# A change to a kernel

A Trainium2 kernel in raw Bass. Each change is traced through the code before it is run; then its result is given, and at the end why.

## The inputs

From the reference program:

~~~python
kernel_name = 'mk_sandwich_d2_jaxref_r4_3179f4'
~~~

The reference program's inputs, by name, type and shape:

~~~text
L0_attn_x: float32 [2, 1024, 1024]
L0_attn_Win: float32 [128, 1024]
L0_attn_bin: float32 [128]
L0_attn_ln1_w: float32 [4, 128]
L0_attn_ln1_b: float32 [4, 128]
L0_attn_phz_re: float32 [4, 128]
L0_attn_phz_im: float32 [4, 128]
L0_attn_lc_re: float32 [4, 128]
L0_attn_lc_im: float32 [4, 128]
L0_attn_sc_lin: float32 [4, 128]
L0_attn_ln2_w: float32 [4, 128]
L0_attn_ln2_b: float32 [4, 128]
L0_attn_W1: float32 [4, 512, 128]
L0_attn_b1: float32 [4, 512]
L0_attn_W2: float32 [4, 128, 512]
L0_attn_b2: float32 [4, 128]
L0_attn_lnl_w: float32 [128]
L0_attn_lnl_b: float32 [128]
L0_attn_Wout: float32 [1024, 128]
L0_attn_bout: float32 [1024]
L0_ffn_w1q: float32 [2752, 256]
L0_ffn_a1: float32 [2, 1024]
L0_ffn_b1: float32 [2752, 2]
L0_ffn_w3q: float32 [2752, 256]
L0_ffn_a3: float32 [2, 1024]
L0_ffn_b3: float32 [2752, 2]
L0_ffn_w2q: float32 [1024, 688]
L0_ffn_a2: float32 [2, 2752]
L0_ffn_b2: float32 [1024, 2]
L1_attn_Wq: float32 [1024, 1024]
L1_attn_Wkv: float32 [1024, 512]
L1_attn_Wo: float32 [1024, 1024]
L1_attn_bo: float32 [1024]
L1_ffn_W_org: float32 [1024, 1024]
L1_ffn_lora_down: float32 [8, 1024, 64]
L1_ffn_lora_up: float32 [8, 64, 1024]
L1_ffn_lora_keys: float32 [8, 128]
L1_ffn_Wq: float32 [128, 1024]
~~~

## The kernel

This version passes the check below. Parts that the changes do not touch are left out, as marked.

~~~python
from contextlib import ExitStack
import numpy as np
import concourse.bass as bass
from concourse import mybir
F32 = mybir.dt.float32
F32R = mybir.dt.float32r
ACT = mybir.ActivationFunctionType
ALU = mybir.AluOpType
AX = mybir.AxisListType.X
MUL, ADD, SUB = ALU.mult, ALU.add, ALU.subtract
NT = 16
D = 1024
# ... lines 13 to 21 left out
class Sig:
    def __init__(self, k, name, by=1, of=None, n=0):
        self.s = of.s if of else k.ctx.enter_context(k.nc.semaphore("s_" + name))
        self.by, self.n = by, n + (of.n if of else 0)
    def __call__(self, n):
        return self.s, (self.n + n) * self.by
# ... lines 28 to 39 left out
class K:
    def __init__(self, nc, ctx, io, out):
# ... lines 42 to 51 left out
        self.cst_in = Sig(self, "cst_in", 16)
        self.mh = Sig(self, "mh")
        self.mine = {e: Own(Sig(self, "own_" + e)) for e in ("act", "dve")}
        self.bar = Sig(self, "bar")
# ... lines 56 to 59 left out
        self.ldx = [Sig(self, f"ldx{i}", 16) for i in range(4)]
        self.stx = [Sig(self, f"stx{i}", 16) for i in range(4)]
        self.sty = [Sig(self, f"sty{i}", 16) for i in range(4)]
# ... lines 63 to 66 left out
    def sigs(self, pre, names):
        return [Sig(self, pre + n) for n in names.split()]
    def bank(self, b, n=1):
        return self.PS[:, 512 * b:512 * (b + n)]
# ... lines 71 to 166 left out
def load_bias(e, own, bias, ones, buf, loaded, sig):
# ... lines 168 to 174 left out
    e.tensor_tensor(bias[32:33, :], buf[32:33, :], bias[32:33, :].bitcast(F32), SUB).then_inc(sig.s, 1)
class StageA:
    def __init__(self, k, x_src, x_dst, xn_dst):
# ... lines 178 to 201 left out
        self.ldw = {n: Sig(k, "a_ld" + n, 16) for n in ("vec", "win", "rest", "bout")}
# ... lines 203 to 215 left out
    def plan(self):
# ... lines 217 to 220 left out
        for q in range(4):
            s = []
            for l in range(4):
# ... lines 224 to 229 left out
                for m in range(4):
                    s.append(("act", .65, "hid", 4 * l + m))
                    if m < 2:
                        s.append(("pe", .85, "up", 4 * l + m + 2))
                s += [("pe", 3.4, "down", l), ("dve", .6, "add", l)]
            steps.append(s + ln(8))
# ... lines 236 to 240 left out
        while any(at[q] < len(steps[q]) for q in range(4)):
# ... lines 242 to 254 left out
            self.order[e].append((name, q, i))
# ... lines 256 to 455 left out
    def dve(self, e):
# ... lines 457 to 463 left out
        e.tensor_tensor(self.win_l[:, :, :], self.xin[3][:, :].rearrange("p (c n) -> p c n", c=8),
                        self.win_h[:, :, :].bitcast(F32), SUB).then_inc(self.winl.s, 1)
        for i in range(NT + 2):
# ... lines 467 to 478 left out
            if i >= 2:
# ... lines 480 to 483 left out
                e.tensor_tensor(xl[:, :, cols], k.bank(2 * (t % 2), 2).rearrange("p (c n) -> p c n", c=8),
                                xh[:, :, cols].bitcast(F32), SUB).then_inc(self.xl.s, 1)
# ... lines 486 to 500 left out
    def phasors(self, e, own):
# ... lines 502 to 521 left out
        own(e.tensor_tensor(i1, t1, t2, SUB))
# ... lines 523 to 530 left out
    def dve_tab_all(self, e, own, level):
# ... lines 532 to 543 left out
        own(e.tensor_tensor(self.cosT[:, :, n:2 * n], T[2], T[0], SUB))
        own(e.tensor_tensor(self.sinT[:, :, n:2 * n], T[3], T[1], ADD))
        self.square(e, own, cn, sn)
    def square(self, e, own, cn, sn):
# ... lines 548 to 552 left out
        own(e.tensor_tensor(self.sm[:, 12, :], e2, e3, SUB))
# ... lines 554 to 558 left out
    def dve_tab(self, e, own, which):
# ... lines 560 to 564 left out
        for l in ls:
            own(e.scalar_tensor_tensor(out=self.cosT[:, l, n:2 * n], in0=self.cosT[:, l, 0:n], scalar=cn[:, l:l + 1],
                                       in1=self.tmp[:, l % 2, 0, 0:n], op0=MUL, op1=SUB))
# ... lines 568 to 639 left out
class StageB:
    def __init__(self, k, x_src, xn_src, x_dst, xn_dst):
# ... lines 642 to 666 left out
        self.ldn = [Sig(k, f"b_ldn{i}", 16) for i in range(2)]
        self.ldw = Sig(k, "b_ldw", 16)
        (self.zero_s, self.whi_s, self.wlo_s, self.tr_s, self.xt_s, self.fold_s, self.usb_s, self.xsum_s, self.xhi_s,
         self.xlo_s, self.low_s, self.lowc_s, self.lowd_s, self.up_s, self.silu_s, self.gate_s, self.g4_s, self.g1_s,
         self.ghi_s, self.glo_s, self.lora_s, self.u2c_s, self.sel2_s, self.s2hi_s, self.s2lo_s, self.down_s) = k.sigs(
            "b_", "zero whi wlo tr xt fold usb xsum xhi xlo low lowc lowd up silu gate g4 g1 ghi glo lora u2c sel2 "
# ... lines 673 to 959 left out
    def dve_piece(self, e, p):
# ... lines 961 to 964 left out
        e.tensor_tensor(lo, src, hi.bitcast(F32), SUB).then_inc(self.wlo_s.s, 1)
    def dve_prep(self, e, own, n, j):
        t, par = 2 * n + j // 3, n % 2
        if j == 6:
            o3 = self.k.bank(5).rearrange("p (v n) -> p v n", v=2)
            e.wait_ge(*self.lowc_s(n + 1))
            e.tensor_tensor(self.ux[64:96, par, :, :], o3[64:96], self.ur[64:96, :, :].bitcast(F32), SUB
                            ).then_inc(self.lowd_s.s, 1)
        elif j % 3 == 2:
# ... lines 974 to 986 left out
            e.tensor_tensor(self.xsl[:, par, :, cols], xs, self.xsh[:, par, :, cols].bitcast(F32), SUB
# ... lines 988 to 992 left out
    def dve_fold(self, e, n, r):
# ... lines 994 to 1005 left out
        e.tensor_tensor(self.gfl[0:rows, r, :], gf, self.gfh[0:rows, r, :].bitcast(F32), SUB).then_inc(self.glo_s.s, 1)
    def dve_s2(self, e, n):
        e.wait_ge(*self.s2hi_s(n + 1))
        e.tensor_tensor(self.gfl[64:96, 5, :], self.k.bank(5)[64:96, 0:256], self.gfh[64:96, 5, :].bitcast(F32), SUB
# ... lines 1010 to 1046 left out
                if s == 8 and n > 0:
                    T.dve_x_nm(e, 2 * n - 1)
                if 4 <= s <= 10 and n < 7:
                    self.dve_prep(e, own, n + 1, s - 4)
        self.dve_fold(e, 7, 5)
        self.dve_s2(e, 7)
        self.dve_down(e, own, 14, y)
        e.wait_ge(*self.down_s(16))
        T.dve_y(e, own, 15, y)
        T.dve_x(e, own, 14)
        T.dve_y_nm(e, 15)
        T.add(e, 15)
        T.dve_x_nm(e, 14)
        T.dve_x(e, own, 15)
        T.dve_x_nm(e, 15)
    def dve_down(self, e, own, t, y):
        T = self.tail
        e.wait_ge(*self.down_s(t + 1))
        T.dve_y(e, own, t, y)
        T.dve_y_nm(e, t)
        T.add(e, t)
    def pool(self, e):
        T = self.tail
        for t in range(NT):
            T.pool_y(e, t)
            if t < 14:
                T.pool_x(e, t)
        T.pool_x(e, 14)
        T.pool_x(e, 15)
ROUNDS = [(kt, max(128 * kt, 512 * half), 512 * half + 512) for half in range(2) for kt in range(4 * half + 4)]
MAXES = [(t, s, min(128 * t + 128, s + 512)) for t in range(8) for s in range(0, 128 * t + 128, 512)]
SCALE = float(1.0 / 32 ** 0.5)
SLOTS = [(r, g) for r in range(12) for g in range(4)]
HEADS = (0, 2, 4, 6, 1, 3, 5, 7)
LEAD = 12
def q_slots(first, step0, second, step1):
    return [first + step0 * n for n in range(8)] + [second + step1 * n for n in range(8)]
def q_job(o):
    return o, q_slots(48 * o - 112, 2, 48 * o - 94, 2), (48 * o - 95, 48 * o - 73)
JOBS = [("K0", None, None), ("K1", None, None), (0, None, None), (1, None, None), (2, None, None)]
JOBS += [q_job(3), q_job(4), q_job(5), (6, q_slots(172, 2, 188, 2), (194, 204)),
         ("K2", q_slots(208, 1, 217, 1), (217, 226)), (7, q_slots(230, 1, 239, 1), (241, 248)), q_job(8), q_job(9), q_job(10),
         ("K3", q_slots(405, 1, 414, 1), (414, 423)), (11, q_slots(427, 1, 436, 2), (436, 452)), q_job(12), q_job(13),
         q_job(14), q_job(15)]
JOB = {job[0]: n for n, job in enumerate(JOBS)}
RELOAD = [239 + 3 * n for n in range(8)] + [263 + 3 * n for n in range(8)]
class StageC:
    def __init__(self, k, xn_src):
        self.k, self.xn_src = k, xn_src
        nc = k.nc
        with ExitStack() as ctx:
            def sb(name, shape, dt=F32):
                return ctx.enter_context(nc.sbuf_tensor("c_" + name, shape, dt))
            self.xth, self.xtl = sb("xth", [128, 8, 1024], F32R), sb("xtl", [128, 8, 1024], F32R)
            self.K4, self.Q4 = sb("K4", [128, 8, 1024], F32R), sb("Q4", [128, 12, 1024], F32R)
            self.V = sb("V", [128, 8, 2, 8, 32])
            self.qh, self.ql = sb("qh", [128, 2, 512], F32R), sb("ql", [128, 512], F32R)
            self.wh, self.wl = sb("wh", [128, 8, 128], F32R), sb("wl", [128, 8, 128], F32R)
            self.mT = [sb(f"mT{i}", [32, 128], F32R) for i in range(2)]
            self.cH, self.cS = sb("cH", [128, 1024]), sb("cS", [128, 1024])
            self.raw = sb("raw", [128, 8, 128])
            with ExitStack() as early:
                self.x1l = early.enter_context(nc.sbuf_tensor("c_x1l", [128, 4, 1024], F32R))
                xin = [early.enter_context(nc.sbuf_tensor(f"c_xin{i}", [128, 1024], F32)) for i in range(2)]
                self.wh2, self.wl2 = (early.enter_context(nc.sbuf_tensor(f"c_w{i}2", [128, 8, 128], F32R)) for i in "hl")
            self.P, self.S = sb("P", [128, 3, 4, 512]), sb("S", [128, 4, 512])
        self.maskw = k.maskw
        self.mc = k.cmat[:, 0:64].rearrange("p (i g t) -> p i g t", i=2, g=4)
        self.rs = k.cmat[:, 64:80]
        self.xin = [xin[0][:, :], xin[1][:, :], self.cH[:, :], self.cS[:, :]]
        self.x1h, self.x1m = self.Q4[:, 0:8, :], self.Q4[:, 8:12, :]
        self.raws = {1: self.V[:, 6:8, :, :, :].rearrange("p a b g d -> p (a b g d)").rearrange("p (c n) -> p c n", c=8)}
        self.wvh = [self.K4[:, 4 * q, :].rearrange("p (c n) -> p c n", c=4) for q in range(2)]
        self.wvl = [self.K4[:, 4 * q + 2, :].rearrange("p (c n) -> p c n", c=4) for q in range(2)]
        self.x1_d = nc.dram_tensor("x1_d", (2, 128, 8, 1024), F32, kind="Internal").ap()
        (self.given_s, self.xtr_s, self.xhi_s, self.xlo_s, self.vmm_s, self.vcp_s, self.qmm_s, self.qhi_s, self.qlo_s,
         self.whi_s, self.wlo_s, self.amax_s, self.mx_s, self.mtr_s, self.mtc_s, self.score_s, self.exp_s, self.diag_s,
         self.psum_s, self.pv_s, self.sum_s, self.evv_s, self.evs_s, self.rec_s, self.mul_s) = k.sigs(
            "c_", "given xtr xhi xlo vmm vcp qmm qhi qlo whi wlo amax mx mtr mtc score exp diag psum pv sum evv evs rec mul")
        self.x0 = [k.used["x"][i] + k.extra[i] for i in range(4)]
# ... lines 1127 to 1134 stand in the diff
        self.tables()
    def tables(self):
        self.step_at, self.evac_at, self.place_at, self.split_at = {}, {}, {}, {}
        for n, (what, slots, place) in enumerate(JOBS):
            if slots:
                for q, S in enumerate(slots):
                    self.step_at[S] = (n, q)
                self.evac_at[slots[7] + 1], self.evac_at[slots[15] + 1] = (n, 0), (n, 1)
                self.place_at[place[0]], self.place_at[place[1]] = (n, 0), (n, 1)
                self.split_at[slots[15] + 2] = n + 1
        turns = [(0, a) for a in range(48)] + [(0, 48)] + [(1, a) for a in range(LEAD)]
        for o in range(16):
            for s in range(48):
                A = 48 * o + s + 48 + LEAD
                if A < 768:
# ... lines 1150 to 1157 stand in the diff
    def turn_bank(self, o, a):
        return self.k.bank((3, 4, 6)[self.turn[o, a] % 3])
    def ldx(self, i, n):
        s = self.k.ldx[i]
        return s(self.x0[i] + n)
    def weight(self, n):
        io = self.k.io
        if n < 2:
            return io["wv"][:, 128 * n:128 * n + 128]
        what = JOBS[n - 1][0]
        if n == 2 or what in ("K2", "K3"):
            b = 0 if n == 2 else 1
            return io["wk"][:, 128 * b:128 * b + 128]
        j = HEADS[what % 8]
        return io["wq"][:, 128 * j:128 * j + 128]
    @staticmethod
    def piece_of(n):
        return 2 if n < 2 else n + 1
    @staticmethod
    def job_bank(n, part):
# ... lines 1178 to 1188 stand in the diff
    def sp_w(self, e, n):
        if n < len(JOBS) + 1:
            if n > 1:
                e.wait_ge(*self.wlo_s(1 if n == 2 else n))
            e.dma_start(self.raws.get(n, self.raw[:, :, :]), self.weight(n).rearrange("(c p) n -> p c n", p=128)).then_inc(self.wld[n % 2].s, 16)
    def sp_x(self, e, u):
        t = (u + 8) % 16
        if u >= 4:
            e.wait_ge(*self.xtr_s(u - 3))
        e.dma_start(self.xin[u % 4], self.xn_src[128 * t:128 * t + 128, :]).then_inc(self.k.ldx[u % 4].s, 16)
    def sp_place(self, e, n, part):
        what = JOBS[n][0]
        c = slice(512 * part, 512 * part + 512)
        e.wait_ge(*self.qlo_s(2 * n + part + 1))
        if what in ("K0", "K1", "K2", "K3"):
            first = (1, 0, 0, 1)[int(what[1])]
            if what == "K1":
                e.wait_ge(*self.given_s(3))
            elif what != "K0":
                e.wait_ge(*self.score_s(192 if what == "K2" else 384))
# ... lines 1209 to 1216 stand in the diff
            e.wait_ge(*self.x1st(16))
        if o >= 3:
            e.wait_ge(*self.score_s(48 * (o - 2)))
# ... lines 1220 to 1227 stand in the diff
            e.wait_ge(*self.score_s(48 * (o - 2)))
        q = 4 * (o % 3)
        e.dma_start(self.Q4[96:97, q:q + 4, :].bitcast(F32).rearrange("a q (t n) -> a (q t) n", n=128),
                    self.mT[o % 2][:, :].bitcast(F32)).then_inc(self.mrow[o % 2].s, 16)
    def sp_finish(self, e, E, step):
        k, den, c = self.k, self.den[E % 2], slice(512 * (E % 2), 512 * (E % 2) + 512)
        sums, recs = k.sum_d[4 * E:4 * E + 4, :], k.rec_d[4 * E:4 * E + 4, :]
        n = 7 * (E // 2)
        if step == 0:
            e.wait_ge(*self.evs_s(E + 1))
            e.dma_start(sums, self.cS[0:128:32, c]).then_inc(den.s, 16)
        elif step == 1:
            e.wait_ge(*den(n + 1))
            if E > 0:
                e.wait_ge(*self.den[1 - E % 2](7 * ((E - 1) // 2) + 3))
            e.dma_start(self.rs[:, :], sums.rearrange("a (x y) -> (a x) y", y=16)).then_inc(den.s, 16)
        elif step == 2:
            e.wait_ge(*self.rec_s(E + 1))
            e.dma_start(recs.rearrange("a (x y) -> (a x) y", y=16), self.rs[:, :]).then_inc(den.s, 16)
        elif step == 3:
            e.wait_ge(*den(n + 3))
            for q in range(4):
                e.dma_start(self.cS[32 * q:32 * q + 32, c], recs[q, :].partition_broadcast(32)).then_inc(den.s, 16)
        else:
            b, j = E // 16, HEADS[E % 16 // 2]
# ... lines 1253 to 1259 stand in the diff
    def sp(self, e):
        self.sp_x(e, 0)
        self.sp_w(e, 0)
        self.sp_w(e, 1)
        for u in range(1, 4):
            self.sp_x(e, u)
        self.sp_w(e, 2)
        for u in range(4, 16):
            self.sp_x(e, u)
            if u == 11:
                self.sp_w(e, 3)
            if u >= 14:
                self.sp_place(e, 0, u - 14)
        self.sp_w(e, 4)
        for part in range(2):
            self.sp_place(e, 1, part)
        for n in (2, 3):
            for part in range(2):
                self.sp_place(e, n, part)
            self.sp_w(e, n + 3)
        self.sp_place(e, 4, 0)
        self.sp_mrow(e, 0)
        self.sp_place(e, 4, 1)
        self.sp_w(e, 7)
        for o in range(16):
            for s in range(48):
                S = 48 * o + s
                for step in range(5):
                    E = self.finish_at(S, step)
                    if E is not None:
                        self.sp_finish(e, E, step)
                if S in self.place_at:
                    self.sp_place(e, *self.place_at[S])
                if S in self.split_at:
                    self.sp_w(e, self.split_at[S] + 2)
                if s == 40 and o < 15:
                    self.sp_mrow(e, o + 1)
        self.sp_finish(e, 30, 4)
        for step in range(5):
            self.sp_finish(e, 31, step)
        for i in range(2):
            e.wait_ge(*self.ctx[i](16))
    def pe_x(self, e, u):
        k, bk = self.k, 2 * (u % 2)
        e.wait_ge(*self.ldx(u % 4, u // 4 + 1))
        if u >= 2:
            e.wait_ge(*self.xlo_s(u - 1))
        for c in range(8):
            m = e.transpose(k.PS[:, 512 * bk + 128 * c:512 * bk + 128 * c + 128], self.xin[u % 4][:, 128 * c:128 * c + 128],
                            k.ident)
        m.then_inc(self.xtr_s.s, 1)
    def x_of(self, early, c, cols):
        if early:
            return self.x1h[:, c, cols], (self.x1m if c < 4 else self.x1l)[:, c % 4, cols]
        return self.xth[:, c, cols], self.xtl[:, c, cols]
    def pe_v(self, e, u):
        o = self.k.bank(4 + u % 2)[:, 0:256]
        cols = slice(128 * (u % 8), 128 * (u % 8) + 128)
        e.wait_ge(*self.xlo_s(u + 1))
        if u == 0:
            e.wait_ge(*self.wlo_s(2))
        if u >= 2:
            e.wait_ge(*self.vcp_s(u - 1))
        for c in range(8):
            h, l = self.x_of(u < 8, c, cols)
            wh, wl = self.wvh[c // 4][:, c % 4, :], self.wvl[c // 4][:, c % 4, :]
            e.matmul(o, h, wh, start=c == 0, stop=False)
            e.matmul(o, h, wl, start=False, stop=False)
            m = e.matmul(o, l, wh, start=False, stop=c == 7)
        m.then_inc(self.vmm_s.s, 1)
    def pe_job(self, e, n, q):
        what, slots, _ = JOBS[n]
        part, c = q // 8, q % 8
        if c == 0:
            if part == 0:
                e.wait_ge(*self.wlo_s(self.piece_of(n) + 1))
            if what == 8:
                e.wait_ge(*self.x1ld[part](8))
            if slots:
                e.wait_ge(*self.qlo_s(2 * n + part))
            elif n > 0:
                e.wait_ge(*self.qlo_s(2 * n + part - 1))
            if n == 1 and part == 0:
                e.wait_ge(*self.vcp_s(16))
        cols = slice(512 * part, 512 * part + 512)
        o = self.k.bank(self.job_bank(n, part))
        h, l = self.x_of(what == "K0", c, cols)
        wh, wl = self.w(self.piece_of(n))
        e.matmul(o, wh[:, c, :], h, start=c == 0, stop=False)
        e.matmul(o, wh[:, c, :], l, start=False, stop=False)
        m = e.matmul(o, wl[:, c, :], h, start=False, stop=c == 7)
        if c == 7:
            m.then_inc(self.qmm_s.s, 1)
    def pe_turn(self, e, o, a):
        n = self.turn[o, a]
        if n >= 3:
            o2, a2 = self.turns[n - 3]
            if a2 >= 49:
                e.wait_ge(*self.evs_s(2 * o2 + (1 if a2 == 49 else 0)))
            else:
                e.wait_ge(*(self.mtc_s(o2 + 1) if a2 == 48 else self.mx_s(48 * o2 + a2 + 1)))
# ... lines 1361 to 1370 stand in the diff
    def pe_mrow(self, e, o):
        e.wait_ge(*self.mx_s(48 * o + 48))
        bank = self.pe_turn(e, o, 48)
        e.transpose(bank[0:32, 0:128], self.mc[:, o % 2, :, :].rearrange("p g t -> p (g t)"), self.k.ident
                    ).then_inc(self.mtr_s.s, 1)
    def pe_score(self, e, o, r, g):
        kt, lo, hi = ROUNDS[r]
        i = 48 * o + 4 * r + g
        if r == 0 and g == 0:
            e.wait_ge(*self.mrow[o % 2](o // 2 + 1))
        if i >= 3:
            e.wait_ge(*self.exp_s(i - 2))
        e.matmul(self.k.bank(i % 3)[:, 0:hi - lo], self.K4[0:97, HEADS[o % 8], 128 * kt:128 * kt + 128],
                 self.Q4[0:97, 4 * (o % 3) + g, lo:hi], start=True, stop=True).then_inc(self.score_s.s, 1)
    def pe_pv(self, e, o, r):
        k, (kt, lo, hi) = self.k, ROUNDS[r]
        half = lo // 512
        E = 2 * o + half
        e.wait_ge(*self.exp_s(48 * o + 4 * r + 4))
        if lo == 128 * kt:
            e.wait_ge(*self.diag_s(8 * o + kt + 1))
        if kt == 0 and E > 0:
            e.wait_ge(*self.evv_s(E))
        P = self.P[:, (12 * o + r) % 3, :, :]
        for g in range(4):
            m = e.matmul(k.bank(5)[32 * g:32 * g + 32, lo - 512 * half:512], self.V[:, kt, o // 8, HEADS[o % 8], :],
                         P[:, g, 0:hi - lo], start=kt == 0, stop=kt == 4 * half + 3, skip_group_check=True)
        m.then_inc(self.pv_s.s, 1)
    @staticmethod
    def sum_turn(E):
        return (E // 2, 49) if E % 2 == 0 else (E // 2 + 1, 50)
    def pe_sum(self, e, E):
        k = self.k
        e.wait_ge(*self.psum_s(self.adds(E // 2, (3, 11)[E % 2])))
        bank = self.pe_turn(e, *self.sum_turn(E))
        for g in range(4):
            m = e.matmul(bank[32 * g:32 * g + 32, :], k.ones[:, 0:32], self.S[:, g, :], start=True, stop=True,
                         skip_group_check=True)
        m.then_inc(self.sum_s.s, 1)
    def pe(self, e):
        for u in range(18):
            if u < 16:
                self.pe_x(e, u)
            if u > 1:
                self.pe_v(e, u - 2)
            if u in (10, 11):
                for q in range(8):
                    self.pe_job(e, 0, 8 * (u - 10) + q)
        for n in (1, 2):
            for q in range(16):
                self.pe_job(e, n, q)
        ahead = [(0, a) for a in range(48)] + [(1, a) for a in range(LEAD)]
        for q in range(32):
            self.pe_job(e, 3 + q // 16, q % 16)
            for o, a in ahead[max(0, 5 * (q - 8) // 2):max(0, 5 * (q - 7) // 2)]:
                self.pe_amax(e, o, a)
                if a == 47:
                    self.pe_mrow(e, 0)
        for o in range(16):
            for s, (r, g) in enumerate(SLOTS):
                S = 48 * o + s
                self.pe_score(e, o, r, g)
                A = S + 48 + LEAD
                if A < 768:
                    self.pe_amax(e, A // 48, A % 48)
                if s == 38 and o < 15:
# ... lines 1437 to 1448 stand in the diff
        if n < len(JOBS) + 1:
            e.wait_ge(*self.wld[n % 2](n // 2 + 1))
            if n < 2:
                raw = self.raws.get(n, self.raw[:, :, :])
                for q in range(2):
                    m = e.copy(self.wvh[q][:, :, 128 * n:128 * n + 128], raw[:, 4 * q:4 * q + 4, :])
                m.then_inc(self.whi_s.s, 1)
                return
            if n >= 4:
                e.wait_ge(*self.qmm_s(2 * n - 4 if n < 7 else 2 * n - 2))
            e.copy(self.w(n)[0][:, :, :], self.raw[:, :, :]).then_inc(self.whi_s.s, 1)
    def act_x(self, e, u):
        cols = slice(128 * (u % 8), 128 * (u % 8) + 128)
        e.wait_ge(*self.xtr_s(u + 1))
        e.copy((self.x1h if u < 8 else self.xth)[:, :, cols], self.k.bank(2 * (u % 2), 2).rearrange("p (c n) -> p c n", c=8)
               ).then_inc(self.xhi_s.s, 1)
    def act_v(self, e, u):
        e.wait_ge(*self.vmm_s(u + 1))
        src = self.k.bank(4 + u % 2)[:, 0:256]
        e.copy(self.V[:, u % 8, :, (u // 8 + 1) % 2:8:2, :], src.rearrange("p (b g d) -> p b g d", b=2, g=4)
               ).then_inc(self.vcp_s.s, 1)
# ... lines 1470 to 1477 stand in the diff
        if o >= 2:
            e.wait_ge(*self.mrow[o % 2](o // 2))
        e.copy(self.mT[o % 2][:, :], self.turn_bank(o, 48)[0:32, 0:128]).then_inc(self.mtc_s.s, 1)
    def act_x1(self, e, n):
        part, q, low = n // 8, n // 2 % 4, n % 2
        c = slice(512 * part, 512 * part + 512)
        e.wait_ge(*self.xlo_s(4 * part + 4))
        x = (self.x1m if q < 2 else self.x1l)[:, 2 * q % 4:2 * q % 4 + 2, c] if low else self.x1h[:, 2 * q:2 * q + 2, c]
        e.dma_start(self.x1_d[low, :, 2 * q:2 * q + 2, c], x.bitcast(F32)).then_inc(self.x1st.s, 16)
    def act_reload(self, e, n):
        part, q, low = n // 8, n // 2 % 4, n % 2
        c = slice(512 * part, 512 * part + 512)
        e.wait_ge(*self.qmm_s(2 * JOB[7] + part + 1))
        e.dma_start((self.xtl if low else self.xth)[:, 2 * q:2 * q + 2, c].bitcast(F32), self.x1_d[low, :, 2 * q:2 * q + 2, c]
                    ).then_inc(self.x1ld[part].s, 16)
    def act_exp(self, e, o, r, g):
        kt, lo, hi = ROUNDS[r]
        i, R = 48 * o + 4 * r + g, 12 * o + r
        e.wait_ge(*self.score_s(i + 1))
        if g == 0 and R >= 3:
            e.wait_ge(*self.pv_s(R - 2))
            e.wait_ge(*self.psum_s(self.adds(*divmod(R - 3, 12))))
        e.activation(self.P[:, R % 3, g, 0:hi - lo], self.k.bank(i % 3)[:, 0:hi - lo], ACT.Exp, scale=SCALE).then_inc(self.exp_s.s, 1)
    def act_evac(self, e, E, sums):
        c = slice(512 * (E % 2), 512 * (E % 2) + 512)
        if sums:
            e.wait_ge(*self.sum_s(E + 1))
            if E >= 2:
                e.wait_ge(*self.mul_s(E - 1))
            e.copy(self.cS[:, c], self.turn_bank(*self.sum_turn(E))).then_inc(self.evs_s.s, 1)
            return
        e.wait_ge(*self.pv_s(12 * (E // 2) + (4, 12)[E % 2]))
        if E >= 2:
            e.wait_ge(*self.ctx[E % 2](E // 2))
        e.copy(self.cH[:, c], self.k.bank(5)).then_inc(self.evv_s.s, 1)
    def act(self, e):
        for u in range(19):
            if u < 16:
                self.act_x(e, u)
            if u == 0:
                self.act_w(e, 0)
                self.act_w(e, 1)
            if u in (6, 12):
                self.act_w(e, 2 if u == 6 else 3)
            if u >= 3:
                self.act_v(e, u - 3)
            if u in (12, 13):
                self.act_job(e, 0, u - 12)
            if 6 <= u < 14:
                self.act_x1(e, 2 * u - 12)
                self.act_x1(e, 2 * u - 11)
        for n in range(1, 5):
            for part in range(2):
                self.act_job(e, n, part)
                if n == 4 and part == 0:
                    self.act_mrow(e, 0)
            if n < 4:
                self.act_w(e, n + 3)
# ... lines 1536 to 1550 stand in the diff
                    self.act_w(e, self.split_at[S] + 1)
                if S in RELOAD:
                    self.act_reload(e, RELOAD.index(S))
                if s == 39 and o < 15:
                    self.act_mrow(e, o + 1)
        for sums in range(2):
            self.act_evac(e, 31, sums)
    def dve_w(self, e, n):
        if n < len(JOBS) + 1:
            e.wait_ge(*self.whi_s(n + 1))
            if n < 2:
                c = slice(128 * n, 128 * n + 128)
                raw = self.raws.get(n, self.raw[:, :, :])
                for q in range(2):
                    m = e.tensor_tensor(self.wvl[q][:, :, c], raw[:, 4 * q:4 * q + 4, :], self.wvh[q][:, :, c].bitcast(F32), SUB)
                m.then_inc(self.wlo_s.s, 1)
                return
            wh, wl = self.w(n)
            e.tensor_tensor(wl[:, :, :], self.raw[:, :, :], wh[:, :, :].bitcast(F32), SUB).then_inc(self.wlo_s.s, 1)
    def dve_x(self, e, u):
        cols = slice(128 * (u % 8), 128 * (u % 8) + 128)
        src = self.k.bank(2 * (u % 2), 2).rearrange("p (c n) -> p c n", c=8)
        e.wait_ge(*self.xhi_s(u + 1))
        if u < 8:
            e.tensor_tensor(self.x1m[:, :, cols], src[:, 0:4, :], self.x1h[:, 0:4, cols].bitcast(F32), SUB)
            e.tensor_tensor(self.x1l[:, :, cols], src[:, 4:8, :], self.x1h[:, 4:8, cols].bitcast(F32), SUB).then_inc(self.xlo_s.s, 1)
        else:
# ... lines 1578 to 1587 stand in the diff
        n = hi - lo
        m, r = self.mc[:, o % 2, g, t:t + 1], self.turn_bank(o, a)[:, 0:n]
        e.wait_ge(*self.amax_s(48 * o + a + 1))
        if a == 0 and o >= 2:
            e.wait_ge(*self.mtr_s(o - 1))
        if hi < 128 * t + 128:
            e.tensor_reduce(m, r, AX, ALU.max).then_inc(self.mx_s.s, 1)
            return
        if lo > 0:
            e.wait_ge(*self.mx_s(48 * o + a))
        e.tensor_tensor_reduce(out=r, in0=r, in1=self.maskw[:, 512 - n:512], scale=1.0, scalar=m if lo > 0 else -3.0e38,
                               op0=ADD, op1=ALU.max, accum_out=m).then_inc(self.mx_s.s, 1)
    def dve_rec(self, e, E):
        e.wait_ge(*self.den[E % 2](7 * (E // 2) + 2))
        e.reciprocal(self.rs[:, :], self.rs[:, :]).then_inc(self.rec_s.s, 1)
    def dve(self, e):
        k = self.k
        for u in range(16):
            self.dve_x(e, u)
            if u == 0:
                self.dve_w(e, 0)
                self.dve_w(e, 1)
                e.memset(self.maskw[:, 0:384], 0.0).then_inc(self.given_s.s, 1)
            if u in (6, 12):
                self.dve_w(e, 2 if u == 6 else 3)
            if u in (12, 13):
                self.dve_job(e, 0, u - 12)
        e.wait_ge(*self.vmm_s(16))
        e.memset(self.K4[96:97, 0:8:2, :].bitcast(F32), -1.0).then_inc(self.given_s.s, 1)
        e.memset(self.K4[96:97, 1:8:2, :].bitcast(F32), -1.0).then_inc(self.given_s.s, 1)
        e.wait_ge(*self.given_s(3))
        for n in (1, 2):
            for part in range(2):
                self.dve_job(e, n, part)
            self.dve_w(e, n + 3)
        ahead = [(0, a) for a in range(48)] + [(1, a) for a in range(LEAD)]
        for q in range(32):
            for o, a in ahead[max(0, 5 * (q - 8) // 2):max(0, 5 * (q - 7) // 2)]:
                self.dve_amax(e, o, a)
            if q % 8 == 7:
                self.dve_job(e, 3 + q // 16, q % 16 // 8)
            if q == 15:
                self.dve_w(e, 6)
        for o in range(16):
            for s in range(48):
                S = 48 * o + s
                A = S + 48 + LEAD
                if A < 768:
                    self.dve_amax(e, A // 48, A % 48)
                if S in self.evac_at:
                    self.dve_job(e, *self.evac_at[S])
                if S in self.split_at:
                    self.dve_w(e, self.split_at[S] + 1)
                E = self.finish_at(S, 2)
                if E is not None:
                    self.dve_rec(e, E)
        self.dve_rec(e, 31)
    def pool_mul(self, e, E):
        c = slice(512 * (E % 2), 512 * (E % 2) + 512)
        e.wait_ge(*self.den[E % 2](7 * (E // 2) + 7))
        e.tensor_tensor(self.cH[:, c], self.cH[:, c], self.cS[:, c], MUL).then_inc(self.mul_s.s, 1)
    def pool(self, e):
        S, adds = self.S, 0
        for o in range(16):
            for r, (kt, lo, hi) in enumerate(ROUNDS):
                P, E = self.P[:, (12 * o + r) % 3, :, :], 2 * o + r // 4 - r // 8
                n, at = hi - lo, lo - 512 * (lo // 512)
                e.wait_ge(*self.exp_s(48 * o + 4 * r + 4))
                if lo == 128 * kt:
                    e.affine_select(out=P[:, :, 0:128], in_=P[:, :, 0:128], compare_op=ALU.is_ge, fill=0.0, base=0,
                                    pattern=[[0, 4], [1, 128]], channel_multiplier=-1).then_inc(self.diag_s.s, 1)
                if kt == 0:
                    continue
                if r == 8 and o > 0:
                    self.pool_mul(e, 2 * o - 1)
                if r == 11:
                    self.pool_mul(e, 2 * o)
                before = S
                if kt == 1:
                    before = self.P[:, (12 * o + r - 1) % 3, :, :]
# ... lines 1668 to 1673 left out
                elif at > 0:
                    e.tensor_copy(S[:, :, 0:at], before[:, :, 0:at])
                e.tensor_tensor(S[:, :, at:512], before[:, :, at:512], P[:, :, 0:n], ADD).then_inc(self.psum_s.s, 1)
                adds += 1
        self.pool_mul(e, 31)
class StageO:
    def __init__(self, k, x_src, x_dst, xn_dst):
# ... lines 1681 to 1695 left out
        self.ldw = [Sig(k, f"o_ldw{i}", 16) for i in range(4)]
        self.ldi = [Sig(k, f"o_ldi{i}", 16) for i in range(3)]
        self.ldb, k.ldd = Sig(k, "o_ldb", 16), Sig(k, "o_ldd", 16)
# ... lines 1699 to 1781 left out
    def dve(self, e):
# ... lines 1783 to 1785 left out
        for c in range(8):
            e.wait_ge(*self.whi(c + 1))
            e.tensor_tensor(self.wl[:, c, :], self.stg[c][:, :], self.wh[:, c, :].bitcast(F32), SUB).then_inc(self.wlo.s, 1)
        for i in range(1, NT + 6):
# ... lines 1790 to 1799 left out
            if i - 1 < NT:
# ... lines 1801 to 1803 left out
                e.tensor_tensor(l[:, :, :], self.inr[t % 3][:, :].rearrange("p (c n) -> p c n", c=8), h[:, :, :].bitcast(F32), SUB
# ... lines 1805 to 1811 left out
class StageD:
    def __init__(self, k, old, x_src, xn_src, x_dst):
        self.k, self.xn_src = k, xn_src
        nc = k.nc
        with ExitStack() as ctx:
# ... lines 1817 to 1826 left out
            self.xT.append((sb("h1", [128, 8, 128], F32R), sb("l1", [128, 8, 128], F32R)))
        self.wos = [self.wo, self.yr[0], self.yr[1]]
        self.ldo = [Sig(k, "d_ldo", 16, old.ldw[i], 2) for i in range(3)]
        self.ldi = [Sig(k, "d_ldi", 16, old.ldi[i], (6, 5)[i]) for i in range(2)]
        (self.cd, self.cp, self.ca, self.ups, self.eff, self.sum, self.tr) = k.sigs(
            "d_", "cd cp ca ups eff sum tr")
        self.whi, self.wlo = Sig(k, "d_whi", 1, old.whi, 8), Sig(k, "d_wlo", 1, old.wlo, 8)
        self.xhi, self.xlo, self.out = (Sig(k, "d_out", 1, s, NT) for s in (old.xhi, old.xlo, old.out))
# ... lines 1835 to 1983 left out
    def dve_chunk(self, e, c):
# ... lines 1985 to 1991 left out
        e.tensor_tensor(l[:, c % 8, :], wo, h[:, c % 8, :].bitcast(F32), SUB).then_inc(self.wlo.s, 1)
    def dve(self, e):
# ... lines 1994 to 2005 left out
        for i in range(1, NT + 4):
# ... lines 2007 to 2014 left out
            if i - 1 < NT:
# ... lines 2016 to 2018 left out
                e.tensor_tensor(l[:, :, :], k.bank(0, 2).rearrange("p (c n) -> p c n", c=8), h[:, :, :].bitcast(F32), SUB
# ... lines 2020 to 2023 left out
def program(nc, io, out):
    with ExitStack() as ctx:
# ... lines 2026 to 2028 left out
        stages.append(StageD(k, stages[3], s[4], s[5], out))
# ... lines 2030 to 2124 left out
~~~

## The check

Each version is built for the chip and then run in the instruction-level simulator with its race detector on. The run must end, and the outputs must be finite and agree with the reference within bounds. A version can fail by a data race, a semaphore race, a deadlock, NaN or inf, wrong values, a read of memory that it has not written, or a refusal by the build. The simulator fills memory that was never written with NaN and refuses most reads of bytes that still belong to an earlier tile. The race detector takes semaphore waits and drains, with what follows from them, as order. Queue order serves between TensorE's matmuls and transposes, except in the row-tile case below; on another engine it does not order a compute instruction's write after an earlier compute instruction's read, whatever the distance. It also counts as data races, when nothing orders them, two engines on one PSUM bank and 32-partition quadrant, reads included; two matmuls from different row tiles of one tiling mode into one bank and quadrant; and two Pool instructions in which different Q7 cores both read or both write the same 16 partitions, the cores being counted from each operand's start partition. A wait on an engine's compute instruction covers its earlier compute instructions. Most reads of SBUF or PSUM bytes last written under another tensor's name are refused, padding included.

## Change 1, to the kernel above

~~~diff
--- before.py
+++ after.py
@@ -1127,8 +1127,7 @@
         for i in range(4):
             k.extra[i] += 4
         self.wld = [Sig(k, f"c_wld{i}", 16) for i in range(2)]
-        self.placed = [Sig(k, f"c_placed{g}", 16) for g in range(4)]
-        self.k4 = Sig(k, "c_k4", 16)
+        self.placed, self.k4 = ([Sig(k, f"c_{n}{part}", 16) for part in range(2)] for n in ("placed", "k4"))
         self.mrow = [Sig(k, f"c_mrow{i}", 16) for i in range(2)]
         self.den, self.ctx = [Sig(k, f"c_den{i}", 16) for i in range(2)], [Sig(k, f"c_ctx{i}", 16) for i in range(2)]
         self.x1st, self.x1ld = Sig(k, "c_x1st", 16), [Sig(k, f"c_x1ld{i}", 16) for i in range(2)]
@@ -1150,8 +1149,8 @@
                     turns.append((A // 48, A % 48))
                 if s == 38 and o < 15:
                     turns.append((o + 1, 48))
-                if s == 7 and o > 0 or s == 23:
-                    turns.append((o, 49 if s == 23 else 50))
+                if s == 9 and o > 0 or s == 25:
+                    turns.append((o, 49 if s == 25 else 50))
         turns.append((16, 50))
         self.turn = {t: n for n, t in enumerate(turns)}
         self.turns = turns
@@ -1178,11 +1177,13 @@
         return 7 if JOBS[n][1] else 5 + 2 * part if n else 6 + part
     def w(self, n):
         return (self.wh2, self.wl2) if n in (3, 5) else (self.wh, self.wl)
+    def low(self, n, part):
+        return self.cH[:, 512:1024].bitcast(F32R) if 1 <= n < 5 and part else self.ql[:, :]
     def done(self, n, part):
         what = JOBS[n][0]
         if what in ("K0", "K1", "K2", "K3"):
-            return [self.k4(24 * int(what[1]) + 12 * part + 12)]
-        return [self.placed[g](6 * what + 3 * part + 3) for g in range(4)]
+            return self.k4[part](12 * int(what[1]) + 12)
+        return self.placed[part](12 * what + 12)
     @staticmethod
     def adds(o, r):
         return 10 * o + (max(r, 1) if r < 4 else max(r, 5) - 1)
@@ -1209,8 +1210,8 @@
                 e.wait_ge(*self.amax_s(192 if what == "K2" else 384))
             for g in range(4):
                 j, s = 2 * g + first, slice(32 * g, 32 * g + 32)
-                for r, q in ((0, self.qh[s, part, :]), (32, self.qh[s, part, :]), (64, self.ql[s, :])):
-                    e.dma_start(self.K4[r:r + 32, j, c].bitcast(F32), q.bitcast(F32)).then_inc(self.k4.s, 16)
+                for r, q in ((0, self.qh[s, part, :]), (32, self.qh[s, part, :]), (64, self.low(n, part)[s, :])):
+                    e.dma_start(self.K4[r:r + 32, j, c].bitcast(F32), q.bitcast(F32)).then_inc(self.k4[part].s, 16)
             return
         o = what
         if o == 0:
@@ -1220,8 +1221,8 @@
             e.wait_ge(*self.amax_s(48 * (o - 2)))
         for g in range(4):
             q, s = 4 * (o % 3) + g, slice(32 * g, 32 * g + 32)
-            for r, x in ((0, self.qh[s, part, :]), (32, self.ql[s, :]), (64, self.qh[s, part, :])):
-                e.dma_start(self.Q4[r:r + 32, q, c].bitcast(F32), x.bitcast(F32)).then_inc(self.placed[g].s, 16)
+            for r, x in ((0, self.qh[s, part, :]), (32, self.low(n, part)[s, :]), (64, self.qh[s, part, :])):
+                e.dma_start(self.Q4[r:r + 32, q, c].bitcast(F32), x.bitcast(F32)).then_inc(self.placed[part].s, 16)
     def sp_mrow(self, e, o):
         e.wait_ge(*self.mtc_s(o + 1))
         if o >= 3:
@@ -1253,7 +1254,7 @@
             e.wait_ge(*self.mul_s(E + 1))
             e.dma_start(k.ctxT[128 * j:128 * j + 128, 1024 * b + c.start:1024 * b + c.stop], self.cH[:, c]
                         ).then_inc(self.ctx[E % 2].s, 16)
-    FINISH = (10, 13, 17, 20, 35)
+    FINISH = (11, 14, 18, 21, 37)
     def finish_at(self, S, step):
         o, s = divmod(S - self.FINISH[step], 48)
         return 2 * o - 1 if s == 0 and o > 0 else 2 * o if s == 16 and o >= 0 else None
@@ -1361,10 +1362,11 @@
         return self.turn_bank(o, a)
     def pe_amax(self, e, o, a):
         g, (t, lo, hi) = a // 12, MAXES[a % 12]
-        if a % 12 == 0:
-            e.wait_ge(*self.placed[g](6 * (o + 1)))
-        if a == 0 and o in (0, 8, 12):
-            e.wait_ge(*self.k4({0: 48, 8: 72, 12: 96}[o]))
+        for part in range(2):
+            if a == 0:
+                e.wait_ge(*self.placed[part](12 * o + 12))
+            if a == 0 and o in (0, 8, 12):
+                e.wait_ge(*self.k4[part]({0: 24, 8: 36, 12: 48}[o]))
         bank = self.pe_turn(e, o, a)
         e.matmul(bank[:, 0:hi - lo], self.Q4[0:96, 4 * (o % 3) + g, 128 * t:128 * t + 128],
                  self.K4[0:96, HEADS[o % 8], lo:hi], start=True, stop=True).then_inc(self.amax_s.s, 1)
@@ -1437,12 +1439,13 @@
                     self.pe_mrow(e, o + 1)
                 if S in self.step_at:
                     self.pe_job(e, *self.step_at[S])
-                if g == 3 and S > 3:
-                    self.pe_pv(e, *divmod(S // 4 - 1, 12))
-                if s == 7 and o > 0:
+                if g == 1 and S > 8:
+                    self.pe_pv(e, *divmod(S // 4 - 2, 12))
+                if s == 9 and o > 0:
                     self.pe_sum(e, 2 * o - 1)
-                if s == 23:
+                if s == 25:
                     self.pe_sum(e, 2 * o)
+        self.pe_pv(e, 15, 10)
         self.pe_pv(e, 15, 11)
         self.pe_sum(e, 31)
     def act_w(self, e, n):
@@ -1470,8 +1473,7 @@
     def act_job(self, e, n, part):
         e.wait_ge(*self.qmm_s(2 * n + part + 1))
         if n > 0:
-            for w in self.done(n - 1, part):
-                e.wait_ge(*w)
+            e.wait_ge(*self.done(n - 1, part))
         e.copy(self.qh[:, part, :], self.k.bank(self.job_bank(n, part))).then_inc(self.qhi_s.s, 1)
     def act_mrow(self, e, o):
         e.wait_ge(*self.mtr_s(o + 1))
@@ -1536,15 +1538,15 @@
         for o in range(16):
             for s, (r, g) in enumerate(SLOTS):
                 S = 48 * o + s
+                if s == 10 and o > 0:
+                    self.act_evac(e, 2 * o - 1, 1)
+                if s == 26:
+                    self.act_evac(e, 2 * o, 1)
                 self.act_exp(e, o, r, g)
-                if s == 4 and o > 0:
+                if s == 6 and o > 0:
                     self.act_evac(e, 2 * o - 1, 0)
-                if s == 9 and o > 0:
-                    self.act_evac(e, 2 * o - 1, 1)
-                if s == 20:
+                if s == 22:
                     self.act_evac(e, 2 * o, 0)
-                if s == 25:
-                    self.act_evac(e, 2 * o, 1)
                 if S in self.evac_at:
                     self.act_job(e, *self.evac_at[S])
                 if S in self.split_at:
@@ -1578,10 +1580,11 @@
             e.tensor_tensor(self.xtl[:, :, cols], src, self.xth[:, :, cols].bitcast(F32), SUB).then_inc(self.xlo_s.s, 1)
     def dve_job(self, e, n, part):
         e.wait_ge(*self.qhi_s(2 * n + part + 1))
-        if n + part > 0:
-            for w in self.done(n - 1 + part, 1 - part):
-                e.wait_ge(*w)
-        e.tensor_tensor(self.ql[:, :], self.k.bank(self.job_bank(n, part)), self.qh[:, part, :].bitcast(F32), SUB
+        before = [(0, 0)] if (n, part) == (0, 1) else [(0, 1)] if (n, part) == (1, 0) else \
+            [(n - 1, part)] if 2 <= n < 5 or (n, part) == (5, 0) else [(n - 1 + part, 1 - part)] if n >= 5 else []
+        for m in before:
+            e.wait_ge(*self.done(*m))
+        e.tensor_tensor(self.low(n, part), self.k.bank(self.job_bank(n, part)), self.qh[:, part, :].bitcast(F32), SUB
                         ).then_inc(self.qlo_s.s, 1)
     def dve_amax(self, e, o, a):
         g, (t, lo, hi) = a // 12, MAXES[a % 12]
~~~

### Trace

1. Hunks in order.
 - `__init__`: four `placed[g]` and one `k4` become `placed[part]` and `k4[part]`.
 - `tables`: sum turns move from s=7/23 to 9/25.
 - New `low(n, part)`: `cH[:, 512:1024]` for jobs 1–4, part 1, else `ql`. `done` returns one pair.
 - `sp_place`: source and semaphore of the K4 and Q4 DMAs.
 - `FINISH`: (11, 14, 18, 21, 37).
 - `pe_amax`: placement waits only at a=0, for both parts.
 - `pe`: PV at g=1, two rounds back; sums at 9/25; a further `pe_pv` at the tail.
 - `act_job`: one wait. `act`: sum evacuations at 10/26 before the exp, PV evacuations at 6/22 after it.
 - `dve_job`: new list `before`.

2. Construction. The generator yields two lists, unpacked into two names; it runs inside a method, so `k` is visible. Names are c_placed0/1 and c_k40/1, four semaphores against five. `done` returns a (semaphore, value) pair and every caller stars it: `e.wait_ge(*self.done(*m))`.

3. Counts. One (job, part) issues 4 groups × 3 = 12 DMAs. K0 and K1 give `k4[part]` 24, K2 36, K3 48, matching `{0: 24, 8: 36, 12: 48}`. Job o gives `placed[part]` 12·o+12, which `pe_amax` asks for.
Can later DMAs of the same part fill an earlier count? The DMAs of (n, part) follow `qlo_s(2 * n + part + 1)`, which follows `qhi`, which follows ACT's wait on `done(n-1, part)`. For successive o this is the same semaphore at its full value. Around K2 the chain runs through job 6 and back to job 7, with ACT having waited on each. The Trainium skill's DMA page says that only the full increment means landed data; every wait here is for a full batch, and the next batch on its semaphore is issued only after ACT has waited for that full batch. Closed.

4. Groups. Waits for groups 1–3 at a=12, 24, 36 are gone, but a=0 now waits for all 12 DMAs of both parts. Does that come too early for SP? For o=3, amax (3,0) issues at S=84 and the places are at 49 and 71. For o=6: 228 against 204; o=7: 276 against 248; K2: 324 against 226; K3: 516 against 423. In the prologue, (0,0) issues at q=8 of the 32 and needs job 2, whose matmuls are earlier on PE. (1,0) is index 48, at q=27 (slice 47:50), and needs job 3; SP places (3,1) before (4,0) and `sp_mrow(0)`. No cycle.

5. `ql` reuse. Writers are (0,0), (0,1), (1,0), (2,0), (3,0), (4,0), (5,0), (5,1), (6,0) and so on. Waits: (0,1) on (0,0); (1,0) on (0,1); (2,0) to (4,0) on the part 0 before; (5,0) on (4,0); (5,1) on `done(5, 0)`; (6,0) on `done(5, 1)`. Each names the last reader of the buffer.

6. The cH half. Writers are (1,1) to (4,1); (2,1) to (4,1) wait on `done(n-1, 1)`. (1,1) has an empty list: who touched cH before? `xin[2]` is cH, last loaded for u=14 and read by the transposes that raise `xtr_s` to 15. ACT's `act_x(14)` waits for 15 and raises `xhi`; DVE's `dve_x(14)` waits on that before the job. Closed for both the load and the read.
Who overwrites it next? `act_evac(1, 0)` at o=1, s=6 copies bank 5 into `cH[:, 512:1024]` after `pv_s(12)`. The last placement reading it is (4,1), o=2, count 36 on `placed[1]`. PE waits for 36 at amax (2,0), S=96−60=36, and issues PV round 11 at S=53. The evacuation is therefore behind the DMA through PE. E=0 uses only columns 0–511. The operand is `[128,512]` in SBUF, F32 bitcast to F32R of equal size, written and read under cH's own name.

7. PV schedule. `g == 1 and S > 8` starts at S=9 with round 0 and ends at S=765 with 191−2=189, (15,9); then (15,10) and (15,11), 192 in all. Does bank 5 still hold job 4 part 0 when round 0 writes without an `evv` wait? DVE's `dve_job(4, 0)` is at q=23, its amax 47 at q=27; `pe_mrow(0)` waits for `mx_s(48)`, so PE is past that read. Later, E=2o−1 ends at s=5 and is evacuated at s=6; round 12o comes at s=9 and waits `evv_s(2o)`. The even half ends at s=21, evacuation at 22, next start at 25.

8. P ring. `act_exp` at round R waits for `pv_s(R - 2)`, meaning round R−3, which PE issues at slot 4(R−3+2)+1 = 4R−3, before score 4R. For r=2 at s=8 this is the round issued at s=5. One slot of three stays free for the exp. No cycle.

9. Sums. The table order of turns is amax, mrow, sum at 9/25; PE's loop has the same order, so banks and `pe_turn` indices agree. ACT evacuates at s=10, before exp 10; PE's sum at s=9 needs score 9, hence exp through index 6, already issued. It also needs psum 10·o, the last add of o−1, which needs `pool_mul(2o-2)`, den count 7, SP step 3 at S=48(o−1)+37. That is earlier.
The S buffer's wait stands in lines left out of `pool`. Supposing r=1 waits for the sum at s=9, the first exp needing that add is r=3 at s=12; for r=5 it is r=7 (`adds(o, 4)`=4) at s=28, after the sum at 25 and the evacuation at 26. Both close.

10. Finish. Odd E: steps at s=11, 14, 18, 21, 37; even E: 27, 30, 34, 37 and 5 of the next o. At s=37 SP runs step 3 of 2o, then step 4 of 2o−1, which needs `mul_s(2o)`: Pool at r=8, needing exp count 36, independent of later SP work. ctx for E=2o−2 is issued at s=5, before the evacuation of 2o at s=22; for 2o−3 at s=37 of o−1, before s=6. cS: E at s=10/26 waits `mul_s(E - 1)`, pool work of the previous o. At the end E=30 has steps 747, 750, 754, 757, and 773 falls past 767, supplied by `sp_finish(e, 30, 4)`; E=29's step 4 is at 757, inside the loop.

11. ACT order. For each E the PV evacuation (6/22) precedes the sum evacuation (10/26), so SP's wait on `evs_s` covers cH before Pool multiplies. `act_job` at n=1–4 waits its own part of the previous job, so `qh[part]` is free.

12. Weighing. No fault was found. The riskiest new access is the cH half as job scratch: its entry is closed by `e.wait_ge(*self.xhi_s(u + 1))` and its exit by PE's `placed[1]` wait before round 11's PV. The residual doubt is the left-out wait in `pool`. The forecast is a pass.

Verdict before the run: it passes the check (chance of passing: 85 in 100).

### Result

The version passed the check. It also gave the right result on a Trainium2 chip.

## Why change 1 passed

A near version failed with a semaphore race:

~~~text
SemaphoreRace: Activation (I-16746) waits for semaphore $222 s_c_k4 >= 576, which can be met by SP (I-480) (incremented it to 400), SP (I-481) (incremented it to 416), SP (I-482) (incremented it to 432), SP (I-483) (incremented it to 448), SP (I-484) (incremented it to 464), SP (I-485) (incremented it to 480), SP (I-486) (incremented it to 496), SP (I-487) (incremented it to 512), SP (I-488) (incremented it to 528), SP (I-489) (incremented it to 544), SP (I-490) (incremented it to 560), SP (I-491) (incremented it to 576) and also by SP (I-484) (incremented it to 464), SP (I-485) (incremented it to 480), SP (I-486) (incremented it to 496), SP (I-487) (incremented it to 512), SP (I-488) (incre [cut]
~~~

From that version to this one (the hunks that bear on the fault; 4 others are left out):

~~~diff
--- before.py
+++ after.py
@@ -1128,6 +1128,5 @@
             k.extra[i] += 4
         self.wld = [Sig(k, f"c_wld{i}", 16) for i in range(2)]
-        self.placed = [Sig(k, f"c_placed{g}", 16) for g in range(4)]
-        self.k4 = Sig(k, "c_k4", 16)
+        self.placed, self.k4 = ([Sig(k, f"c_{n}{part}", 16) for part in range(2)] for n in ("placed", "k4"))
         self.mrow = [Sig(k, f"c_mrow{i}", 16) for i in range(2)]
         self.den, self.ctx = [Sig(k, f"c_den{i}", 16) for i in range(2)], [Sig(k, f"c_ctx{i}", 16) for i in range(2)]
@@ -1184,6 +1183,6 @@
         what = JOBS[n][0]
         if what in ("K0", "K1", "K2", "K3"):
-            return [self.k4(24 * int(what[1]) + 12 * part + 12)]
-        return [self.placed[g](6 * what + 3 * part + 3) for g in range(4)]
+            return self.k4[part](12 * int(what[1]) + 12)
+        return self.placed[part](12 * what + 12)
     @staticmethod
     def adds(o, r):
@@ -1213,5 +1212,5 @@
                 j, s = 2 * g + first, slice(32 * g, 32 * g + 32)
                 for r, q in ((0, self.qh[s, part, :]), (32, self.qh[s, part, :]), (64, self.low(n, part)[s, :])):
-                    e.dma_start(self.K4[r:r + 32, j, c].bitcast(F32), q.bitcast(F32)).then_inc(self.k4.s, 16)
+                    e.dma_start(self.K4[r:r + 32, j, c].bitcast(F32), q.bitcast(F32)).then_inc(self.k4[part].s, 16)
             return
         o = what
~~~

The easiest place to break is the completion count of the placement DMAs. `low` gives jobs 1 to 4, part 1 their own buffer in `cH`, and `before` is empty for (1, 1), so K1's part 1 placements can be issued while its part 0 placements are still in flight. In the starting kernel `dve_job(1, 1)` waited on `done(1, 0)`, because both parts shared `ql`; that kept one counter sound.

The near version calls the same `low`, as a context line shows, but has one `k4`. Its `dve_job` is not printed; the message implies that it too lacks the wait on `done(1, 0)`. Its message shows Activation waiting for 576 = 36·16, which is `24 * int(what[1]) + 12 * part + 12` for K1 part 0, the wait of `act_job(2, 0)`. I-480 to I-491 raise the count from 384 to 576 (400 after the first), twelve DMAs. The second set starts at I-484 and is cut; likely it ends with four DMAs of K1 part 1.

`then_inc(self.k4[part].s, 16)` with `return self.k4[part](12 * int(what[1]) + 12)` prevents this. Within a part, the next batch follows `qlo_s`, then `qhi_s`, then ACT's wait on `done(n - 1, part)`, so nothing later can fill the count. The rule is in the message and in the Trainium skill's DMA page: DMAs in flight together on one semaphore can satisfy a wait early. The near version on a chip: not run.

The trace in hindsight. The forecast was right. Step 3 decided it: twelve increments per job and part, and a chain from each batch back to ACT's full-count wait on the same part. It did not say that parts 0 and 1 can now overlap, which is the reason the split is needed; the near run supplies that. Step 12 named the `cH` half as riskiest, and step 6 closed it with the right lines.



Step 9's treatment of `S` rested on Pool lines that are left out, and said so. The pass settles that doubt, and the chip result agrees.

To carry over. When a second buffer removes a wait that kept two DMA batches apart, check whether both batches increment one semaphore, and trace each full-count wait to see that every later batch on that semaphore is ordered after the wait or after the increments that the wait counts.
